# A change to a kernel

A Trainium2 kernel in raw Bass. Each change is traced through the code before it is run; then its result is given, and at the end why.

## The inputs

From the reference program:

~~~python
kernel_name = 'mk_decoder_postln_d1_seqx_r4_cc5b64'
~~~

The reference program's inputs, by name, type and shape:

~~~text
x: float32 [2, 1024, 256]
ctx_1024: float32 [2, 64, 256]
itok_BxSx64_0_2047: int32 [2, 1024, 64]
L0_attn_Wq: float32 [256, 128]
L0_attn_Wk: float32 [256, 128]
L0_attn_Wv: float32 [256, 256]
L0_attn_Wgk1: float32 [256, 16]
L0_attn_Wgk2: float32 [16, 128]
L0_attn_bgk2: float32 [128]
L0_attn_Wg: float32 [256, 256]
L0_attn_gnw: float32 [16]
L0_attn_Wo: float32 [256, 256]
L0_xattn_W_q: float32 [256, 256]
L0_xattn_W_kv_down: float32 [128, 256]
L0_xattn_W_kv_up: float32 [512, 128]
L0_xattn_W_out: float32 [256, 256]
L0_ffn_ln1_g: float32 [256]
L0_ffn_ln1_b: float32 [256]
L0_ffn_ln2_g: float32 [256]
L0_ffn_ln2_b: float32 [256]
L0_ffn_Wq: float32 [256, 256]
L0_ffn_bq: float32 [256]
L0_ffn_Wk: float32 [256, 256]
L0_ffn_bk: float32 [256]
L0_ffn_Wv: float32 [256, 256]
L0_ffn_bv: float32 [256]
L0_ffn_Wo: float32 [256, 256]
L0_ffn_bo: float32 [256]
L0_ffn_Wr: float32 [256, 8]
L0_ffn_br: float32 [8]
L0_ffn_e_w1: float32 [8, 256, 1024]
L0_ffn_e_b1: float32 [8, 1024]
L0_ffn_e_w2: float32 [8, 1024, 256]
L0_ffn_e_b2: float32 [8, 256]
~~~

## The kernel

This version passes the check below. Parts that the changes do not touch are left out, as marked.

~~~python
from contextlib import ExitStack
import concourse.bass as bass
from concourse import mybir
F32 = mybir.dt.float32
F32R = mybir.dt.float32r
BF16 = mybir.dt.bfloat16
I32 = mybir.dt.int32
ALU = mybir.AluOpType
ACT = mybir.ActivationFunctionType
AX = mybir.AxisListType
P = 128
B = 2
T = 1024
N = B * T
D = 256
KD = D // P
H = 16
HD = D // H
DK = 8
LOW = 16
NT = N // P
BLK = 512
NB = N // BLK
TB = BLK // P
NCTX = 64
# ... lines 26 to 31 left out
MASKED = -1e30
HG = P // HD
class Steps:
    def __init__(self, sem, names, before=()):
        self.sem, self.names, self.before = sem, list(names), ["start", *before]
        assert len(set(self.names)) == len(self.names)
    def at(self, name, i=0):
        if name in self.before:
            return self.before.index(name) + 1
        return len(self.before) + i * len(self.names) + self.names.index(name) + 1
    def rounds(self, i):
        return len(self.before) + i * len(self.names)
class Kernel:
# ... lines 45 to 48 left out
    def sb(self, ctx, name, shape, dt=F32):
        return ctx.enter_context(self.nc.sbuf_tensor(name, shape, dt))
    def sem(self, name):
        return self.top.enter_context(self.nc.semaphore(name))
    def steps(self, name, names, before=()):
        return Steps(self.sem(name), names, before)
# ... lines 55 to 57 left out
            self.PS = self.top.enter_context(nc.psum_tensor("PS", [P, 8, BLK], F32))
# ... lines 59 to 62 left out
            self.apart = self.sem("apart")
# ... lines 64 to 118 left out
        sb = lambda n, s, dt=F32: self.sb(c, n, s, dt)
# ... lines 120 to 125 left out
    def gla_setup(self, c):
        nc, a, PS, X, ident, G, R, Wvp = self.nc, self.a, self.PS, self.X, self.ident, self.G, self.headsum, self.Wvp
        sb = lambda n, s, dt=F32: self.sb(c, n, s, dt)
# ... lines 129 to 135 left out
        loads = [(self.Wq, "L0_attn_Wq"), (self.Wk, "L0_attn_Wk"), (self.Wgk1, "L0_attn_Wgk1"), (Wv, "L0_attn_Wv"),
                 (self.Wo, "L0_attn_Wo")]
        n_w = 16 * (len(loads) + 3)
        C = self.steps("g_c", ["zero", "zeror", "eps", "ident", "r1", "r2"])
        S = self.steps("g_pe", [n for k in range(NB) for n in (f"t{k}", f"g{k}")])
        V = self.steps("g_dve", [f"x0{k}" for k in range(NB)] + ["wv0", "wv1"] + [f"gn{k}" for k in range(NB)])
        A = self.steps("g_act", [n for k in range(NB) for n in (f"x1{k}", f"silu{k}")])
# ... lines 143 to 208 left out
        nc, PS, XT = self.nc, self.PS, self.XT
        sb = lambda n, s, dt=F32: self.sb(c, n, s, dt)
        lowT, z, az = sb("lowT", [LOW, BLK]), sb("z", [P, N]), sb("az", [P, N])
        S = self.steps("gg_pe", ["low", "q", "k", "z"])
        A = self.steps("gg_act", ["low", "z", "abs", "q", "exp"])
# ... lines 214 to 234 left out
                    e.wait_ge(A.sem, A.at("low", i))
# ... lines 236 to 241 left out
                    e.wait_ge(S.sem, S.at("low", i))
# ... lines 243 to 278 left out
    def gla_scan(self, c):
        nc, PS, XTp, Wvp = self.nc, self.PS, self.XTp, self.Wvp
        sb = lambda n, s, dt=F32: self.sb(c, n, s, dt)
        self.O = O = sb("O", [P, NT, D])
        with ExitStack() as c2:
            sb2 = lambda n, s, dt=F32: self.sb(c2, n, s, dt)
            kv, hs = sb2("kv", [P, 2, T]), sb2("hs", [P, 2, T])
            R, RW = 5, 3
# ... lines 287 to 293 left out
            C = self.steps("gs_pool", [f"qh{j}" for j in range(HD) if on_pool(j)])
# ... lines 295 to 334 left out
                        def turn(t):
                            e.wait_ge(A.sem, A.at("o3", i))
                            if t >= 2:
                                e.wait_ge(A.sem, A.at(f"tok{t - 2}", i))
                            for g in range(4):
                                last = e.transpose(PS[:, 6 + t % 2, g * P:(g + 1) * P], OT[:, g, t * P:(t + 1) * P], self.ident[:, :])
                            last.then_inc(S.sem, 1)
# ... lines 342 to 409 left out
    def gla_out(self, c):
        idxT, cid, win, L = self.idxT, self.cid, self.win, self.L
        nc, PS, X, O, G = self.nc, self.PS, self.X, self.O, self.G
        sb = lambda n, s, dt=F32: self.sb(c, n, s, dt)
# ... lines 414 to 417 left out
        A = self.steps("go_act", ["ogT1", "sd"])
# ... lines 419 to 421 left out
        R = 8
        assert NB * 4 * 4 == NCTX
        hot, cntT = sb("c_hot", [P, R, T], BF16), sb("c_cntT", [P, T])
        lc, none = sb("c_lc", [P, T // P, P]), sb("c_none", [P, T // P, P])
        CS = self.steps("cc_pe", [f"c{r}" for r in range(R)], before=["zero"])
        CS2 = self.steps("cc_pe2", ["turn"])
        CV = self.steps("cc_dve", [f"hot{r}" for r in range(R)])
# ... lines 429 to 479 left out
                    e.wait_ge(S.sem, S.at("turn", i))
# ... lines 481 to 485 left out
                e.wait_ge(CV2.sem, CV2.at("none"))
# ... lines 487 to 509 left out
                    e.wait_ge(S.sem, S.at("turn", i))
# ... lines 511 to 528 left out
                e.wait_ge(CS2.sem, CS2.at("turn"))
# ... lines 530 to 533 left out
                e.wait_ge(CV2.sem, CV2.at("none"))
# ... lines 535 to 539 left out
        sb = lambda n, s, dt=F32: self.sb(c, n, s, dt)
# ... lines 541 to 543 left out
        self.half = sb("c_half", [P, 2, HD])
# ... lines 545 to 555 left out
        self.C = self.steps("cs_pool", ["z1", "z2", "z3", "z4", "z5", "cid", "m16a", "half_a", "w1", "sa1", "m16b", "half_b", "w2", "sa2"])
# ... lines 557 to 561 left out
    def cross_constants(self, e):
        a, C, s_w, m16, half, win, selaug, cid = self.a, self.C, self.s_cw, self.m16, self.half, self.win, self.selaug, self.cid
# ... lines 564 to 574 left out
        sel = lambda t, op, fill, base, pattern, cm: e.affine_select(out=t, in_=t, compare_op=op, fill=fill, base=base,
                                                                     pattern=pattern, channel_multiplier=cm)
# ... lines 577 to 589 left out
    def cross_setup(self):
        nc, PS = self.nc, self.PS
        WqT, WoutT, Kblk, Vblk, half = self.WqT, self.WoutT, self.Kblk, self.Vblk, self.half
        wq, wout, up, down, ctx = self.wq, self.wout, self.up, self.down, self.ctx
        m16, idx, idxT, s_i, s_w, C = self.m16, self.idx, self.idxT, self.s_i, self.s_cw, self.C
# ... lines 595 to 670 left out
    def cross_blocks(self, c):
        nc, PS, X, L, ident = self.nc, self.PS, self.X, self.L, self.ident
        sb = lambda n, s, dt=F32: self.sb(c, n, s, dt)
# ... lines 674 to 677 left out
        Wq, K = parts("c_Wqp", [P, KD, D]), parts("c_Kp", [P, B, KD, HG, NCTX])
        Lr, identr = sb("c_Lr", [P, B, T // P, NCTX], F32R), sb("c_idr", [P, P], F32R)
# ... lines 680 to 685 left out
        VC = self.steps("cb_const", ["Whi", "Khi", "Wlo", "Klo", "L", "ident"])
# ... lines 687 to 694 left out
        def blocks(e, body):
# ... lines 696 to 698 left out
        with nc.Block() as block:
# ... lines 700 to 703 left out
            def _(e):
                e.sem_inc(S1.sem, 1)
                e.sem_inc(S2.sem, 1)
                def turn(m):
                    e.wait_ge(A1.sem, A1.at("xs", m))
                    self.transposes(e, xs, 0, (0, 1)).then_inc(S1.sem, 1)
# ... lines 710 to 720 left out
                def scores(m, b, i, t):
                    e.wait_ge(V1.sem, V1.at(f"m{t - 2}" if t >= 2 else "qlo1", m))
                    e.wait_ge(A1.sem, A1.at("q1", m))
                    for g in range(KD):
                        bank = PS[:, 2 * (t % 2) + g, :]
                        for n, (u, v) in enumerate(PASSES):
                            e.matmul(bank, qT[b][u][:, g, t * P:(t + 1) * P], K[v][:, b, g, :, :].rearrange("p h c -> p (h c)"),
                                     start=n == 0, stop=False)
                        last = e.matmul(bank, identr[:, :], Lr[:, b, i * TB + t, :].unsqueeze(1).broadcast_to((P, HG, NCTX)),
                                        start=False, stop=True)
                    last.then_inc(S1.sem, 1)
# ... lines 732 to 736 left out
                def exps(m, b, ks):
                    for k in ks:
# ... lines 739 to 744 left out
                        g, bank = k // 4, PS[:, 4 + k % 2, :]
# ... lines 746 to 755 left out
                        e.wait_ge(V2.sem, V2.at("o0", m))
# ... lines 757 to 764 left out
                    e.wait_ge(V2.sem, V2.at("o1", m))
# ... lines 766 to 790 left out
            def _(e):
# ... lines 792 to 796 left out
                    e.wait_ge(S1.sem, S1.at("turn", m))
                    e.activation(xT[0][:, 1, :], PS[:, 1, :], ACT.Copy).then_inc(A1.sem, 1)
                def q1(m, b):
# ... lines 800 to 822 left out
            def _(e):
# ... lines 824 to 835 left out
                    e.wait_ge(S1.sem, S1.at("turn", m))
# ... lines 837 to 845 left out
                    e.wait_ge(V1.sem, V1.at("q0", m))
                    for g in range(KD):
                        if g:
                            e.wait_ge(A1.sem, A1.at("q1", m))
# ... lines 850 to 852 left out
                def maximum(m, t):
                    e.wait_ge(S1.sem, S1.at(f"s{t}", m))
                    e.tensor_reduce(aug[:, t, NCTX:NCTX + H], s_banks(t).rearrange("p b (h c) -> p (b h) c", c=NCTX),
                                            AX.X, ALU.max, negate=True).then_inc(V1.sem, 1)
# ... lines 857 to 898 left out
    def self_attention(self, experts=True):
        nc = self.nc
        self.parts = nc.dram_tensor("qk_parts", (4, B * D, T), F32).ap()
# ... lines 902 to 917 left out
    def qkv(self, c):
        nc, a, PS, X, V_ = self.nc, self.a, self.PS, self.X, self.V
        sb = lambda n, s, dt=F32: self.sb(c, n, s, dt)
# ... lines 921 to 925 left out
        part = [sb(n, [P, KD, BLK], F32R) for n in ("f_qhi", "f_qlo", "f_khi", "f_klo")]
# ... lines 927 to 929 left out
        A = self.steps("f_act", ["hT1", "q", "k"])
# ... lines 931 to 934 left out
        with nc.Block() as block:
            @block.gpsimd
            def _(e):
                e.memset(V_[:, :, :, HD:2 * HD], 1.0).then_inc(s_z, 1)
# ... lines 939 to 957 left out
            def _(e):
# ... lines 959 to 964 left out
                with e.Fori(0, NB) as i:
                    e.wait_ge(S.sem, S.at("turn", i))
# ... lines 967 to 974 left out
            def _(e):
# ... lines 976 to 983 left out
                with e.Fori(0, NB) as i:
                    e.wait_ge(S.sem, S.at("turn", i))
                    e.tensor_copy(hT[:, 0, :], PS[:, 0, :]).then_inc(V.sem, 1)
                    norm(i + 1)
                    for n, (name, src) in enumerate((("q", qf), ("k", kf))):
                        hi, lo = part[2 * n], part[2 * n + 1]
                        e.wait_ge(A.sem, A.at(name, i))
                        e.wait_ge(s_st, 16 + 16 * 4 * i)
                        e.tensor_copy(hi[:, :, :], src[:, :, :]).then_inc(V.sem, 1)
                        e.wait_ge(V.sem, V.at(name + "hi", i))
                        e.tensor_tensor(lo[:, :, :], src[:, :, :], hi[:, :, :].bitcast(F32), ALU.subtract).then_inc(V.sem, 1)
                    e.wait_ge(S.sem, S.at("v", i))
                    e.wait_ge(s_z, 1)
                    e.tensor_tensor(V_[:, bass.ds(i * TB, TB), :, 0:HD], self.pair_banks(6).rearrange("p t (h d) -> p t h d", h=H),
                                           bv[:, :].rearrange("p (h d) -> p h d", h=H).unsqueeze(1).broadcast_to((P, TB, H, HD)), ALU.add).then_inc(V.sem, 1)
            @block.sync
            def _(e):
# ... lines 1001 to 1007 left out
                dst = self.parts.rearrange("q (b g p) t -> q b p g t", b=B, g=KD)
                with e.Fori(0, B) as b:
                    with e.Fori(0, T // BLK) as cc:
                        for n, name in enumerate(("qhi", "qlo", "khi", "klo")):
                            e.wait_ge(V.sem, V.at(name, b * 2 + cc))
                            e.dma_start(dst[n, b, :, :, bass.ds(cc * BLK, BLK)], part[n][:, :, :].bitcast(F32)).then_inc(s_st, 16)
                e.wait_ge(s_st, 16 + 16 * 4 * NB)
    def attend_buffers(self, c):
# ... lines 1016 to 1074 stand in the diff
        VC = self.steps("a_max", [f"c{u}" for u in range(NU)])
# ... lines 1076 to 1084 stand in the diff
            return 2 * ((p + 1 + slot) % 2)
        with nc.Block() as block:
# ... lines 1087 to 1118 stand in the diff
                    for slot, part in slots:
                        r = HALF * r2 + HD * slot
                        e.dma_start(dst[r:r + HD, :, cols].bitcast(F32), parts[part, n, r2, :, :, cols]).then_inc(sem, 16)
            def load_q(e, p, n, h):
                load_part(e, Q[p], ((0, 0), (1, 0), (3, 1)), n, h, (s_low, s_qh)[h][p])
            def load_k(e, p, n, h):
# ... lines 1125 to 1134 stand in the diff
                        e.wait_ge(SE.sem, SE.at(f"e{HIGH_KEYS}", g))
                        e.sem_inc(self.apart, 1)
                        load_k(e, p, g + 2, 1)
                        e.wait_ge(SE.sem, SE.at(f"e{HIGH}", g))
                        e.sem_inc(self.apart, 1)
                        load_q(e, p, g + 2, 1)
                        e.wait_ge(SE.sem, SE.at(f"e{NB_ - 1}", g))
                        e.sem_inc(self.apart, 1)
                        load_k(e, p, g + 2, 0)
                        load_q(e, p, g + 2, 0)
            @block.tensor
# ... lines 1146 to 1282 stand in the diff
                group(NG // 2 - 1, 0, next_two=False)
                group(NG // 2 - 1, 1, next_one=False, next_two=False)
# ... lines 1285 to 1291 stand in the diff
                e.sem_inc(AO.sem, 1)
# ... lines 1293 to 1299 stand in the diff
                def group(i, p, next_one=True):
# ... lines 1301 to 1310 stand in the diff
                            row_half(g + 1, 1 - p, 1 - ROWS_AT.index(b), p)
                with e.Fori(0, NG // 2 - 1) as i:
                    for p in range(2):
                        group(i, p)
                group(NG // 2 - 1, 0)
                group(NG // 2 - 1, 1, next_one=False)
            @block.vector
            def _(e):
                e.sem_inc(VC.sem, 1)
                e.sem_inc(VP.sem, 1)
                e.sem_inc(VR.sem, 1)
# ... lines 1322 to 1339 stand in the diff
                    e.wait_ge(VC.sem, VC.at(f"c{NU - 1}", m))
                    e.tensor_reduce(nm[:, :, :, :].rearrange("p r s q -> p (r s q)"), M[:, :, :, :, :].rearrange("p r s q k -> p (r s q) k"),
                                    AX.X, ALU.min).then_inc(VP.sem, 1)
                    e.wait_ge(VP.sem, VP.at("min", m))
                    e.tensor_copy(part_cols(0), nm[:, :, :, :]).then_inc(VP.sem, 1)
# ... lines 1345 to 1370 stand in the diff
                        group(i, p)
                group(NG // 2 - 1, 0, next_two=False)
                group(NG // 2 - 1, 1, next_one=False, next_two=False)
    def route_buffers(self, c):
        sb = lambda n, s, dt=F32: self.sb(c, n, s, dt)
        self.route_weights = (sb("r_Wo", [P, KD, D]), sb("r_bo", [P, D]), sb("r_g2", [P, D]), sb("r_b2", [P, D]),
                              sb("r_Wr", [P, KD, E]), sb("r_br", [P, E]), sb("r_eb2", [E, D]), self.sem("r_w"), 16 * 7)
    def load_route_weights(self, e):
        a, (Wo, bo, g2, b2, Wr, br, eb2, s_w, _) = self.a, self.route_weights
# ... lines 1380 to 1385 left out
        nc, a, PS, X, OT = self.nc, self.a, self.PS, self.X, self.OT
        sb = lambda n, s, dt=F32: self.sb(c, n, s, dt)
        NG4 = H // 4
        Wo, bo, g2, b2, Wr, br, eb2, s_w, n_w = self.route_weights
        os_, rec, on, onT = sb("r_os", [P, NG4, BLK]), sb("r_rec", [P, TB, H]), sb("r_on", [P, TB, D]), sb("r_onT", [P, KD, BLK])
# ... lines 1391 to 1582 left out
        sb = lambda n, s, dt=F32: self.sb(c, n, s, dt)
# ... lines 1584 to 1603 left out
    def split_next_weights(self, e, i, p, k):
# ... lines 1605 to 1607 left out
        part = slice(h * raw.shape[1] // 2, (h + 1) * raw.shape[1] // 2)
# ... lines 1609 to 1615 left out
    def experts(self, c):
        nc, a, PS, X = self.nc, self.a, self.PS, self.X
        sb = lambda n, s, dt=F32: self.sb(c, n, s, dt)
# ... lines 1619 to 1627 left out
        A = self.steps("x_act", [f"g{f}" for f in fs], ["b1"])
# ... lines 1629 to 1631 left out
        with nc.Block() as block:
            @block.sync
            def _(e):
# ... lines 1635 to 1640 left out
                dst = self.out.rearrange("b (t p) d -> p (b t) d", p=P)
# ... lines 1642 to 1758 left out
~~~

## The check

Each version is built for the chip and then run in the instruction-level simulator with its race detector on. The run must end, and the outputs must be finite and agree with the reference within bounds. A version can fail by a data race, a semaphore race, a deadlock, NaN or inf, wrong values, a read of memory that it has not written, or a refusal by the build. The simulator fills memory that was never written with NaN and refuses most reads of bytes that still belong to an earlier tile. The race detector takes semaphore waits and drains, with what follows from them, as order. Queue order serves between TensorE's matmuls and transposes, except in the row-tile case below; on another engine it does not order a compute instruction's write after an earlier compute instruction's read, whatever the distance. It also counts as data races, when nothing orders them, two engines on one PSUM bank and 32-partition quadrant, reads included; two matmuls from different row tiles of one tiling mode into one bank and quadrant; and two Pool instructions in which different Q7 cores both read or both write the same 16 partitions, the cores being counted from each operand's start partition. A wait on an engine's compute instruction covers its earlier compute instructions. Most reads of SBUF or PSUM bytes last written under another tensor's name are refused, padding included.

## Change 1, to the kernel above

~~~diff
--- before.py
+++ after.py
@@ -1016,59 +1016,65 @@
         sb = lambda n, s, dt=F32: self.sb(c, n, s, dt)
         self.Q = [sb(f"aQ{p}", [P, 2, T], F32R) for p in range(2)]
         self.K = [sb(f"aK{p}", [P, 2, T], F32R) for p in range(2)]
-        self.identr, self.maskq, self.maskk = sb("a_idr", [P, P], F32R), sb("a_mq", [P, P], F32R), sb("a_mk", [P, P], F32R)
+        self.identr, self.maskq = sb("a_idr", [P, P], F32R), sb("a_mq", [P, P], F32R)
+        self.ident2, self.maskq2 = sb("a_id2", [P, 2, P], F32R), sb("a_mq2", [P, 2, P], F32R)
     AUG = 2 * HD
     HALF = P // 2
     def attend_constants(self, e, s):
-        for t in (self.identr[:, :], self.maskq[:, :], self.maskk[:, :], self.Q[0][:, :, :], self.Q[1][:, :, :],
+        for t in (self.identr[:, :], self.maskq[:, :], self.Q[0][:, :, :], self.Q[1][:, :, :],
                   self.K[0][:, :, :], self.K[1][:, :, :]):
             e.memset(t.bitcast(F32), 0.0).then_inc(s, 1)
-        e.wait_ge(s, 7)
+        e.wait_ge(s, 6)
         sel = lambda t, op, fill, pattern, cm: e.affine_select(out=t[:, :], in_=t[:, :], compare_op=op, fill=fill, base=0,
                                                                pattern=pattern, channel_multiplier=cm).then_inc(s, 1)
         sel(self.identr, ALU.not_equal, 1.0, [[-1, P]], 1)
         sel(self.maskq, ALU.is_ge, MASKED, [[-1, P]], 1)
-        sel(self.maskk, ALU.is_ge, MASKED, [[1, P]], -1)
-        e.wait_ge(s, 10)
+        e.wait_ge(s, 8)
         for p in range(2):
             for r in (self.AUG, self.AUG + self.HALF):
                 e.memset(self.K[p][r:r + 2, 0, :].bitcast(F32), 1.0).then_inc(s, 1)
                 e.memset(self.K[p][r:r + 4, 1, :].bitcast(F32), 1.0).then_inc(s, 1)
-        e.wait_ge(s, 18)
+        e.wait_ge(s, 16)
         for p in range(2):
             for r in (self.AUG, self.AUG + self.HALF):
                 e.memset(self.K[p][r:r + 2, 1, :].bitcast(F32), 0.0).then_inc(s, 1)
-        e.wait_ge(s, 22)
+        e.wait_ge(s, 20)
     def attend(self, c):
         nc, PS, V_, OT, Q, K = self.nc, self.PS, self.V, self.OT, self.Q, self.K
         sb = lambda n, s, dt=F32: self.sb(c, n, s, dt)
         NG, NK, G4, HALF, AUG = B * H // 4, T // P, 4, self.HALF, self.AUG
-        NQ = T // BLK
-        assert NQ == 2 and TB == 4
+        assert T // BLK == 2 and TB == 4
         Vs = [sb(f"aV{p}", [P, NK, G4, 2 * HD]) for p in range(2)]
-        Pb = [sb(f"aP{r}", [P, G4, BLK]) for r in range(2)]
-        ORD = (3, 1, 2, 0)
-        M, nm = sb("a_M", [P, 2, 2, NK, 5]), sb("a_nm", [P, 2, 2, NK])
+        Pb, P2 = [sb(f"aP{r}", [P, G4, BLK]) for r in range(2)], sb("aP2", [P, 2, BLK])
+        ORD = (2, 0, 1, 3)
+        M, nm = sb("a_M", [P, 2, 2, NK, 4]), sb("a_nm", [P, 2, 2, NK])
         nmp = sb("a_nmp", [P, NK, P], F32R)
         part_cols = lambda part: nmp[:, :, :].rearrange("p q (r c) -> p r c q", r=2)[:, :, AUG + part:AUG + part + 4:2, :]
         parts = self.parts.rearrange("q (n s r2 r) t -> q n r2 r s t", s=2, r2=2, r=HD)
-        UNITS = [("diag", 1, 0), ("diag", 1, 1), ("three", 1, 0), ("three", 1, 1), ("two", 1, None)]
-        UNITS += [("full", ORD[o] + TB, s) for o in range(4) for s in range(2)]
-        UNITS += [("diag", 0, 0), ("diag", 0, 1), ("three", 0, 0), ("three", 0, 1), ("two", 0, None)]
+        high = [("q3", 1, 0), ("q3", 1, 1), ("q2", 1, 0), ("q2", 1, 1), ("q1", 1, None)]
+        full = [("full", t, s) for t in range(TB, NK) for s in range(2)]
+        low = [("q3", 0, 0), ("q3", 0, 1), ("q2", 0, 0), ("q2", 0, 1), ("q1", 0, None)]
+        UNITS = high + full + low
         NU, AHEAD = len(UNITS), 3
-        FIRST_KLOW = UNITS.index(("full", ORD[0] + TB, 0))
-        FIRST_QLOW = UNITS.index(("diag", 0, 0))
-        QUADS = [("diag", 1), ("three", 1), ("two", 1), (0, 1), (1, 1), (2, 1), (3, 1), ("diag", 0), ("three", 0), ("two", 0)]
-        BANKS = [(k, j) for k, (kind, _) in enumerate(QUADS) for j in range(2 if kind == "two" else G4)]
-        NB_ = len(BANKS)
-        last_bank = [max(b for b, u in enumerate(BANKS) if u[0] == k) for k in range(len(QUADS))]
+        FIRST_FULL, FIRST_LOW = len(high), len(high) + len(full)
+        QUADS = [("k0", 1), ("k1", 1), ("k2", 1), (0, 1), (1, 1), (2, 1), (3, 1), ("k0", 0), ("k1", 0), ("k2", 0)]
+        BANKS = [(k, j) for k, (kind, _) in enumerate(QUADS) for j in range(2 if kind == "k2" else G4)]
+        NB_, NQD = len(BANKS), len(QUADS)
+        last_bank = [max(b for b, u in enumerate(BANKS) if u[0] == k) for k in range(NQD)]
         HIGH_KEYS, HIGH = last_bank[2], last_bank[6]
         assert NU == 18 and NB_ == 36
-        CHUNKS = {3: 2, 12: 3, 20: 3, 28: 0, 29: 0, 30: 0, 31: 0, 38: 0}
-        TURN_AT, ROWS_AT = 31, (33, 34)
+        diagonal = [k for k, (kind, _) in enumerate(QUADS) if kind in ("k0", "k1", "k2")]
+        buf = {k: P2 for k, (kind, _) in enumerate(QUADS) if kind == "k2"}
+        for n, k in enumerate(k for k in range(NQD) if k not in buf):
+            buf[k] = Pb[n % 2]
+        before_in_buf = {k: next(x for x in [*range(k - 1, -1, -1), *range(NQD - 1, k - 1, -1)] if buf[x] is buf[k]) for k in range(NQD)}
+        UNIT_AT = {3: 3, 4: 4, **{FIRST_FULL + n: 6 + 2 * n for n in range(8)}, 13: 22, 14: 23, 15: 25, 16: 26, 17: 28, 18: 30, 19: 33, 20: 37}
+        TURN_AT, ROWS_AT = 31, (31, 32)
+        PV_AT = [7, 11, 13, 15, 19, 23, 27, 33, 37, 38]
         SE = self.steps("a_e", [f"e{b}" for b in range(NB_)])
-        SC = self.steps("a_c", [f"c{u}" for u in range(NU)] + ["T"])
-        SP = self.steps("a_pv", [f"pv{k}" for k in range(len(QUADS))], before=[f"none{k}" for k in range(len(QUADS))])
+        SC = self.steps("a_c", [f"c{u}" for u in range(NU)])
+        ST = self.steps("a_turn", ["T"])
+        SP = self.steps("a_pv", [f"pv{k}" for k in range(NQD)], before=[f"none{k}" for k in range(NQD)])
         A = self.steps("a_p", [f"p{b}" for b in range(NB_)])
         AO = self.steps("a_o1", ["o1"])
         AR = self.steps("a_ar", ["high", "low"])
@@ -1076,9 +1082,9 @@
         VP = self.steps("a_parts", ["min", "hi", "lo"])
         VR = self.steps("a_vr", ["high", "low"])
         VO = self.steps("a_o0", ["o0"], before=["none"])
-        C0 = self.steps("a_zero", ["nmp", "M"])
-        CZ = self.steps("a_z", ["high", "low"])
-        CV = self.steps("a_vs", ["vs"])
+        C0 = self.steps("a_zero", ["nmp", "M", "vs0"])
+        C = self.steps("a_pool", ["vs", "s0", "t1", "s1", "s2", "zhigh", "s7", "t8", "s8", "s9", "zlow"])
+        s_two = self.sem("a_two")
         s_kh, s_qh, s_low = ([self.sem(f"a_{w}{p}") for p in range(2)] for w in ("kh", "qh", "low"))
         n_half = 16 * 6
         def ring(p, slot):
@@ -1087,32 +1093,69 @@
             @block.gpsimd
             def _(e):
                 e.sem_inc(C0.sem, 1)
-                e.sem_inc(CZ.sem, 1)
-                e.sem_inc(CV.sem, 1)
+                e.sem_inc(C.sem, 1)
                 self.load_route_weights(e)
                 e.memset(nmp[:, :, :].bitcast(F32), 0.0).then_inc(C0.sem, 1)
                 e.memset(M[:, :, :, :, :], -MASKED).then_inc(C0.sem, 1)
-                e.tensor_copy(Vs[0][:, :, :, :], V_[:, 0:NK, 0:G4, :]).then_inc(CV.sem, 1)
-                def values_of(g, p):
+                e.wait_ge(C0.sem, C0.at("M"))
+                e.tensor_copy(Vs[0][:, :, :, :], V_[:, 0:NK, 0:G4, :]).then_inc(C0.sem, 1)
+                e.wait_ge(C0.sem, C0.at("vs0"))
+                def after(name, g):
+                    n = C.names.index(name)
+                    e.wait_ge(C.sem, C.at(C.names[n - 1], g if n else g - 1))
+                def values_next(g, p):
                     n = g + 1
-                    e.wait_ge(SP.sem, SP.at("pv9", g - 1))
-                    e.wait_ge(CZ.sem, CZ.at("low", g - 1))
+                    e.wait_ge(SP.sem, SP.at(f"pv{NQD - 1}", g - 1))
+                    after("vs", g)
                     e.sem_inc(self.apart, 1)
-                    e.tensor_copy(Vs[1 - p][:, :, :, :], V_[:, bass.ds((n // 4) * NK, NK), bass.ds((n % 4) * G4, G4), :]).then_inc(CV.sem, 1)
+                    e.tensor_copy(Vs[1 - p][:, :, :, :], V_[:, bass.ds((n // 4) * NK, NK), bass.ds((n % 4) * G4, G4), :]).then_inc(C.sem, 1)
+                def triangle(g, k):
+                    kind, x = QUADS[k][0], buf[k]
+                    if kind == "k0":
+                        blocks = [x[:, :, 0:P]]
+                    elif kind == "k1":
+                        blocks = [x[:, :, 0:P], x[:, :, 3 * P:4 * P]]
+                    else:
+                        blocks = [x[:, :, :].rearrange("p j (s n) -> p (j s) n", s=2)[:, :, 0:P]]
+                    e.wait_ge(A.sem, A.at(f"p{last_bank[k]}", g))
+                    after(f"t{k}" if kind == "k1" else f"s{k}", g)
+                    e.sem_inc(self.apart, 1)
+                    for n, y in enumerate(blocks):
+                        if n:
+                            e.wait_ge(C.sem, C.at(f"t{k}", g))
+                            e.sem_inc(self.apart, 1)
+                        e.affine_select(out=y, in_=y, compare_op=ALU.is_ge, fill=0.0, base=0, pattern=[[0, G4], [1, P]],
+                                        channel_multiplier=-1).then_inc(C.sem, 1)
+                def zero_rows(g, p, h):
+                    e.wait_ge(SE.sem, SE.at(f"e{HIGH if h else NB_ - 1}", g))
+                    after("zhigh" if h else "zlow", g)
+                    e.sem_inc(self.apart, 1)
+                    for r in (AUG, AUG + HALF):
+                        last = e.memset(Q[p][r:r + 4, :, h * BLK:(h + 1) * BLK].bitcast(F32), 0.0)
+                    last.then_inc(C.sem, 1)
+                def group(i, p, next_one=True, next_two=True):
+                    g = i * 2 + p
+                    if next_one:
+                        values_next(g, p)
+                    else:
+                        e.sem_inc(C.sem, 1)
+                    for k in diagonal[:3]:
+                        triangle(g, k)
+                    if next_two:
+                        zero_rows(g, p, 1)
+                    else:
+                        e.sem_inc(C.sem, 1)
+                    for k in diagonal[3:]:
+                        triangle(g, k)
+                    if next_two:
+                        zero_rows(g, p, 0)
+                    else:
+                        e.sem_inc(C.sem, 1)
                 with e.Fori(0, NG // 2 - 1) as i:
                     for p in range(2):
-                        g = i * 2 + p
-                        values_of(g, p)
-                        for cols, name, b in ((slice(BLK, T), "high", HIGH), (slice(0, BLK), "low", NB_ - 1)):
-                            e.wait_ge(SE.sem, SE.at(f"e{b}", g))
-                            if name == "high":
-                                e.wait_ge(CV.sem, CV.at("vs", g + 1))
-                            else:
-                                e.wait_ge(CZ.sem, CZ.at("high", g))
-                            e.sem_inc(self.apart, 1)
-                            e.memset(Q[p][AUG:AUG + 4, :, cols].bitcast(F32), 0.0)
-                            e.memset(Q[p][AUG + HALF:AUG + HALF + 4, :, cols].bitcast(F32), 0.0).then_inc(CZ.sem, 1)
-                values_of(NG - 2, 0)
+                        group(i, p)
+                group(NG // 2 - 1, 0, next_two=False)
+                group(NG // 2 - 1, 1, next_one=False, next_two=False)
             def load_part(e, dst, slots, n, h, sem):
                 cols = slice(h * BLK, (h + 1) * BLK)
                 for r2 in range(2):
@@ -1125,10 +1168,16 @@
                 load_part(e, K[p], ((0, 2), (1, 3), (3, 2)), n, h, (s_low, s_kh)[h][p])
             @block.sync
             def _(e):
-                for p in range(2):
-                    for h in (1, 0):
-                        load_k(e, p, p, h)
-                        load_q(e, p, p, h)
+                for h in (1, 0):
+                    load_k(e, 0, 0, h)
+                    load_q(e, 0, 0, h)
+                for r2 in range(2):
+                    for h in range(2):
+                        for src, dst in ((self.identr, self.ident2), (self.maskq, self.maskq2)):
+                            e.dma_start(dst[HALF * r2:HALF * (r2 + 1), h, :].bitcast(F32), src[HALF * h:HALF * (h + 1), :].bitcast(F32)).then_inc(s_two, 16)
+                for h in (1, 0):
+                    load_k(e, 1, 1, h)
+                    load_q(e, 1, 1, h)
                 with e.Fori(0, NG // 2 - 1) as i:
                     for p in range(2):
                         g = i * 2 + p
@@ -1146,137 +1195,166 @@
             def _(e):
                 e.sem_inc(SE.sem, 1)
                 e.sem_inc(SC.sem, 1)
-                e.sem_inc(SP.sem, 1 + len(QUADS))
+                e.sem_inc(ST.sem, 1)
+                e.sem_inc(SP.sem, 1 + NQD)
                 tile = lambda t: slice(t * P, (t + 1) * P)
-                def chunk(q, u, r2, m, slot, p, loads):
-                    kind, h, s = UNITS[u]
-                    R, bank = slice(HALF * r2, HALF * r2 + HALF), PS[:, ring(p, slot) + r2, :]
-                    if u == 0 and r2 == 1:
-                        e.wait_ge(s_kh[q], loads)
-                        e.wait_ge(s_qh[q], loads)
-                    if u == FIRST_KLOW and r2 == 1:
-                        e.wait_ge(s_low[q], 2 * loads)
-                    if kind == "full":
-                        last = e.matmul(bank, Q[q][R, s, tile(h)], K[q][R, s, 0:BLK], start=True, stop=True)
-                    elif kind == "diag":
-                        for o in range(4):
-                            t = TB * h + ORD[o]
-                            e.matmul(bank[:, tile(o)], Q[q][R, s, tile(t)], K[q][R, s, tile(t)], start=o == 0, stop=False)
-                        last = e.matmul(bank.rearrange("p (c n) -> p c n", c=4), self.identr[:, :],
-                                        self.maskq[:, :].unsqueeze(1).broadcast_to((P, 4, P)), start=False, stop=True)
-                    elif kind == "three":
-                        k0 = h * BLK
-                        e.matmul(bank[:, 0:3 * P], Q[q][R, s, tile(TB * h + 3)], K[q][R, s, k0:k0 + 3 * P], start=True, stop=True)
-                        last = e.matmul(bank[:, 3 * P:4 * P], Q[q][R, s, tile(TB * h + 1)], K[q][R, s, k0:k0 + P], start=True, stop=True)
-                    else:
-                        k0 = h * BLK
-                        for s in range(2):
-                            last = e.matmul(bank[:, 2 * P * s:2 * P * (s + 1)], Q[q][R, s, tile(TB * h + 2)], K[q][R, s, k0:k0 + 2 * P], start=True, stop=True)
-                    if r2 == 0:
-                        last.then_inc(SC.sem, 1)
+                rows_of = lambda r2: slice(HALF * r2, HALF * r2 + HALF)
                 def ring_free(m, u):
-                    if u >= 2:
-                        e.wait_ge(VC.sem, VC.at(f"c{u - 2}", m))
+                    if u == 0:
+                        e.wait_ge(VC.sem, VC.at(f"c{NU - 2}", m - 1))
                     elif u == 1:
+                        e.wait_ge(VC.sem, VC.at("c0", m))
+                    elif u == 2:
                         e.wait_ge(AR.sem, AR.at("low", m - 1))
                         e.wait_ge(VR.sem, VR.at("low", m - 1))
                     else:
-                        e.wait_ge(VC.sem, VC.at(f"c{NU - 1}", m - 1))
+                        e.wait_ge(VC.sem, VC.at(f"c{u - 2}", m))
+                def unit_full(u, r2, q, slot, p):
+                    kind, t, s = UNITS[u]
+                    last = e.matmul(PS[:, ring(p, slot) + r2, :], Q[q][rows_of(r2), s, tile(t)], K[q][rows_of(r2), s, 0:BLK], start=True, stop=True)
+                    if r2 == 0:
+                        last.then_inc(SC.sem, 1)
+                def unit_diagonal(u, q, slot, p):
+                    kind, h, s = UNITS[u]
+                    bank = [PS[:, ring(p, slot) + r2, :] for r2 in range(2)]
+                    k0 = h * BLK
+                    def scores(r2, c0, s, t, w):
+                        R = rows_of(r2)
+                        e.matmul(bank[r2][:, c0:c0 + w], Q[q][R, s, tile(t)], K[q][R, s, k0:k0 + w], start=c0 == 0, stop=False)
+                    def mask(r2, part, cols):
+                        R = rows_of(r2)
+                        n = cols.shape[1]
+                        return e.matmul(cols, self.ident2[R, part, :], self.maskq2[R, part, :].unsqueeze(1).broadcast_to((HALF, n, P)), start=False, stop=part == 1)
+                    quarters = [x.rearrange("p (c n) -> p c n", n=P) for x in bank]
+                    if kind == "q3":
+                        for r2 in (1, 0):
+                            scores(r2, 0, s, TB * h + 3, 4 * P)
+                        cols = [x[:, 3:4, :] for x in quarters]
+                    elif kind == "q2":
+                        for r2 in (1, 0):
+                            scores(r2, 0, s, TB * h + 2, 3 * P)
+                        for r2 in (1, 0):
+                            scores(r2, 3 * P, s, TB * h, P)
+                        cols = [x[:, 2:4, :] for x in quarters]
+                    else:
+                        for s in range(2):
+                            for r2 in (1, 0):
+                                scores(r2, 2 * P * s, s, TB * h + 1, 2 * P)
+                        cols = [x[:, 1:4:2, :] for x in quarters]
+                    for part in range(2):
+                        for r2 in (1, 0):
+                            last = mask(r2, part, cols[r2])
+                    last.then_inc(SC.sem, 1)
                 def turn(m, slot, p):
                     e.wait_ge(VP.sem, VP.at("lo", m))
                     for qt in range(NK):
                         last = e.matmul(PS[:, ring(p, slot) + qt // TB, tile(qt % TB)], nmp[:, qt // TB * TB + ORD.index(qt % TB), :], self.identr[:, :],
                                         start=True, stop=True)
-                    last.then_inc(SC.sem, 1)
+                    last.then_inc(ST.sem, 1)
                 def scores(b, q, m, first=False):
                     k, j = BANKS[b]
                     kind, h = QUADS[k]
-                    bank, r2 = PS[:, 4 + b % 3, :], j % 2
-                    R, q0 = slice(HALF * r2, HALF * r2 + HALF), h * BLK
+                    bank, R, s = PS[:, 4 + b % 3, :], rows_of(j % 2), j // 2
+                    q0 = h * BLK
                     if b in (0, HIGH + 1):
                         e.wait_ge(AR.sem, AR.at("low" if b else "high", m))
                         e.wait_ge(VR.sem, VR.at("low" if b else "high", m))
                     if not first:
                         e.wait_ge(A.sem, A.at(f"p{(b - 3) % NB_}", m if b >= 3 else m - 1))
-                    if kind == "diag":
-                        for o in range(TB):
-                            t = TB * h + o
-                            e.matmul(bank[:, tile(o)], K[q][R, j // 2, tile(t)], Q[q][R, j // 2, tile(t)], start=o == 0, stop=False)
-                        last = e.matmul(bank.rearrange("p (c n) -> p c n", c=4), self.identr[:, :],
-                                        self.maskk[:, :].unsqueeze(1).broadcast_to((P, 4, P)), start=False, stop=True)
-                    elif kind == "three":
-                        e.matmul(bank[:, P:BLK], K[q][R, j // 2, tile(TB * h)], Q[q][R, j // 2, q0 + P:q0 + BLK], start=True, stop=True)
-                        last = e.matmul(bank[:, 0:P], K[q][R, j // 2, tile(TB * h + 2)], Q[q][R, j // 2, q0 + 3 * P:q0 + BLK], start=True, stop=True)
-                    elif kind == "two":
+                    if kind == "k1":
+                        e.matmul(bank[:, 0:3 * P], K[q][R, s, tile(TB * h + 1)], Q[q][R, s, q0 + P:q0 + BLK], start=True, stop=True)
+                        last = e.matmul(bank[:, 3 * P:BLK], K[q][R, s, tile(TB * h + 3)], Q[q][R, s, q0 + 3 * P:q0 + BLK], start=True, stop=True)
+                    elif kind == "k2":
                         for s in range(2):
-                            last = e.matmul(bank[:, 2 * P * s:2 * P * (s + 1)], K[q][R, s, tile(TB * h + 1)], Q[q][R, s, q0 + 2 * P:q0 + BLK], start=True, stop=True)
+                            last = e.matmul(bank[:, 2 * P * s:2 * P * (s + 1)], K[q][R, s, tile(TB * h + 2)], Q[q][R, s, q0 + 2 * P:q0 + BLK], start=True, stop=True)
                     else:
-                        last = e.matmul(bank, K[q][R, j // 2, tile(kind)], Q[q][R, j // 2, q0:q0 + BLK], start=True, stop=True)
+                        last = e.matmul(bank, K[q][R, s, tile(TB * h if kind == "k0" else kind)], Q[q][R, s, q0:q0 + BLK], start=True, stop=True)
                     last.then_inc(SE.sem, 1)
-                def pv(k, half, p, m):
+                def pv(k, p, m):
                     kind, h = QUADS[k]
-                    end = (k == len(QUADS) - 1 or QUADS[k + 1][1] != h)
-                    if half == 0:
+                    if k in diagonal:
+                        e.wait_ge(C.sem, C.at(f"s{k}", m))
+                    else:
                         e.wait_ge(A.sem, A.at(f"p{last_bank[k]}", m))
-                        if k == 0:
-                            e.wait_ge(CV.sem, CV.at("vs", m))
-                            e.wait_ge(VO.sem, VO.at("o0", m - 1))
-                        elif k == 7:
-                            e.wait_ge(AO.sem, AO.at("o1", m))
-                    if kind == "diag":
-                        moves = [(TB * h + o, o * P, o * P, P) for o in ((0, 1), (2, 3))[half]]
-                    elif kind == "three":
-                        moves = [((TB * h, P, P, 3 * P), (TB * h + 2, 0, 3 * P, P))[half]]
-                    elif kind == "two":
-                        moves = [(TB * h + 1, None, 2 * P, 2 * P)]
+                    if k == 0:
+                        e.wait_ge(VO.sem, VO.at("o0", m - 1))
+                    elif k == diagonal[3]:
+                        e.wait_ge(AO.sem, AO.at("o1", m))
+                    if kind == "k1":
+                        moves = ((TB * h + 1, 0, P, 3 * P), (TB * h + 3, 3 * P, 3 * P, P))
+                    elif kind == "k2":
+                        moves = ((TB * h + 2, None, 2 * P, 2 * P),)
                     else:
-                        moves = [(kind, half * 2 * P, half * 2 * P, 2 * P)]
+                        moves = ((TB * h if kind == "k0" else kind, 0, 0, BLK),)
                     for kt, src, dst, w in moves:
                         for j in range(G4):
-                            x = Pb[k % 2][:, j, src:src + w] if src is not None else Pb[k % 2][:, j % 2, (j // 2) * w:(j // 2 + 1) * w]
+                            x = buf[k][:, j, src:src + w] if src is not None else buf[k][:, j % 2, (j // 2) * w:(j // 2 + 1) * w]
                             last = e.matmul(PS[32 * j:32 * j + 32, 7, dst:dst + w], Vs[p][:, kt, j, :], x,
-                                            start=kind == "diag" and dst == 0, stop=end, skip_group_check=True)
-                    if half == 1 or kind == "two":
-                        last.then_inc(SP.sem, 1)
+                                            start=kind == "k0", stop=k in (6, NQD - 1), skip_group_check=True)
+                    last.then_inc(SP.sem, 1)
+                def warm(n):
+                    for _ in range(n):
+                        e.matmul(PS[:, 7, :].rearrange("p (c n) -> p c n", n=P), self.identr[:, :], self.identr[:, :].unsqueeze(1).broadcast_to((P, 4, P)), start=True, stop=True)
+                def unit(u, q, slot, p):
+                    if UNITS[u][0] == "full":
+                        for r2 in (1, 0):
+                            unit_full(u, r2, q, slot, p)
+                    else:
+                        unit_diagonal(u, q, slot, p)
+                e.wait_ge(s_two, 16 * 8)
                 for u in range(NU):
+                    if u == 0:
+                        e.wait_ge(s_kh[0], n_half)
+                        e.wait_ge(s_qh[0], n_half)
+                    if u == FIRST_FULL:
+                        e.wait_ge(s_low[0], 2 * n_half)
                     if u >= 2:
-                        ring_free(0, u)
-                    for r2 in (1, 0):
-                        chunk(0, u, r2, 0, u - AHEAD, 1, n_half)
-                turn(0, NU - AHEAD, 1)
+                        e.wait_ge(VC.sem, VC.at(f"c{u - 2}", 0))
+                    unit(u, 0, u - AHEAD, 1)
+                    if u >= AHEAD:
+                        warm(2)
                 for u in range(AHEAD):
                     ring_free(1, u)
-                    for r2 in (1, 0):
-                        chunk(1, u, r2, 1, NU - AHEAD + 1 + u, 1, n_half)
+                    if u == 0:
+                        e.wait_ge(s_kh[1], n_half)
+                        e.wait_ge(s_qh[1], n_half)
+                    unit(u, 1, NU - AHEAD + u + (u > 0), 1)
+                    if u == 0:
+                        turn(0, NU - AHEAD + 1, 1)
                 for b in range(3):
                     scores(b, 0, 0, True)
                 def group(i, p, next_one=True, next_two=True):
                     g = i * 2 + p
-                    def next_chunk(u, r2):
-                        m, uu = (g + 1, u) if u < NU else (g + 2, u - NU)
-                        if r2 == 1:
-                            ring_free(m, uu)
-                            if uu == 0:
-                                e.wait_ge(CZ.sem, CZ.at("high", g))
-                            if uu == FIRST_QLOW:
-                                e.wait_ge(CZ.sem, CZ.at("low", g - 1))
-                        chunk(1 - p if u < NU else p, uu, r2, m, u - AHEAD + (u >= NU), p, n_half * (i + 1 + (p == 1 or u >= NU)))
-                    c = 2 * AHEAD
                     for b in range(3, NB_ + 3):
                         if b < NB_:
                             scores(b, p, g)
                         elif next_one:
                             scores(b - NB_, 1 - p, g + 1)
-                        for _ in range(CHUNKS.get(b, 1)):
-                            if next_one and c < 2 * NU or next_two and c < 2 * (NU + AHEAD):
-                                next_chunk(c // 2, 1 - c % 2)
-                            c += 1
+                        for n, at in UNIT_AT.items():
+                            if n < NU and not next_one or n >= NU and not next_two:
+                                continue
+                            m, u, q = (g + 1, n, 1 - p) if n < NU else (g + 2, n - NU, p)
+                            slot = n - AHEAD + (n > NU)
+                            if b == at:
+                                ring_free(m, u)
+                                if u == 0:
+                                    e.wait_ge(s_kh[q], n_half * (i + 2))
+                                    e.wait_ge(s_qh[q], n_half * (i + 2))
+                                    e.wait_ge(C.sem, C.at("zhigh", g))
+                                elif u == FIRST_FULL:
+                                    e.wait_ge(s_low[q], 2 * n_half * (i + 1 + p))
+                                elif u == FIRST_LOW:
+                                    e.wait_ge(C.sem, C.at("zlow", g - 1))
+                                if UNITS[u][0] == "full":
+                                    unit_full(u, 1, q, slot, p)
+                                else:
+                                    unit_diagonal(u, q, slot, p)
+                            elif b == at + 1 and UNITS[u][0] == "full":
+                                unit_full(u, 0, q, slot, p)
                         if b == TURN_AT and next_one:
-                            turn(g + 1, NU - AHEAD, p)
-                        for k in range(len(QUADS)):
-                            if 0 <= b - last_bank[k] - 2 < (1 if QUADS[k][0] == "two" else 2):
-                                pv(k, b - last_bank[k] - 2, p, g)
-                    assert c == 2 * (NU + AHEAD)
+                            turn(g + 1, NU - AHEAD + 1, p)
+                        if b in PV_AT:
+                            pv(PV_AT.index(b), p, g)
                 with e.Fori(0, NG // 2 - 1) as i:
                     for p in range(2):
                         group(i, p)
@@ -1285,7 +1363,7 @@
             def rows(q, r2, h, p):
                 r = AUG + HALF * r2
                 return (Q[q][r:r + 4, :, h * BLK:(h + 1) * BLK],
-                        PS[r:r + 4, ring(p, NU - AHEAD) + h, :].unsqueeze(1).broadcast_to((4, 2, BLK)))
+                        PS[r:r + 4, ring(p, NU - AHEAD + 1) + h, :].unsqueeze(1).broadcast_to((4, 2, BLK)))
             @block.scalar
             def _(e):
                 e.sem_inc(A.sem, 1)
@@ -1293,7 +1371,7 @@
                 e.sem_inc(AR.sem, 1)
                 def row_half(m, q, h, p):
                     if h:
-                        e.wait_ge(SC.sem, SC.at("T", m))
+                        e.wait_ge(ST.sem, ST.at("T", m))
                     e.activation(*rows(q, 0, h, p), ACT.Copy).then_inc(AR.sem, 1)
                 row_half(0, 0, 1, 1)
                 row_half(0, 0, 0, 1)
@@ -1301,10 +1379,10 @@
                     g = i * 2 + p
                     for b, (k, j) in enumerate(BANKS):
                         if j == 0:
-                            e.wait_ge(SP.sem, SP.at(f"pv{(k - 2) % len(QUADS)}", g if k >= 2 else g - 1))
+                            e.wait_ge(SP.sem, SP.at(f"pv{before_in_buf[k]}", g if before_in_buf[k] < k else g - 1))
                         e.wait_ge(SE.sem, SE.at(f"e{b}", g))
-                        e.activation(Pb[k % 2][:, j, :], PS[:, 4 + b % 3, :], ACT.Exp).then_inc(A.sem, 1)
-                        if b == last_bank[7]:
+                        e.activation(buf[k][:, j, :], PS[:, 4 + b % 3, :], ACT.Exp).then_inc(A.sem, 1)
+                        if b == PV_AT[6] + 2:
                             e.wait_ge(SP.sem, SP.at("pv6", g))
                             e.activation(OT[:, g, BLK:2 * BLK], PS[:, 7, :], ACT.Copy).then_inc(AO.sem, 1)
                         if next_one and b in ROWS_AT:
@@ -1322,18 +1400,18 @@
                 e.sem_inc(VO.sem, 2)
                 e.wait_ge(C0.sem, C0.at("M"))
                 def maximum(m, u, slot, p):
-                    kind, h, s = UNITS[u]
+                    kind, t, s = UNITS[u]
                     pair = PS[:, ring(p, slot):ring(p, slot) + 2, :]
-                    quarters = pair.rearrange("p b (c n) -> p b c n", c=4)
                     if kind == "full":
-                        o = ORD.index(h - TB)
-                        dst, src = M[:, :, s, TB + o, (o + 1) % 2], pair
-                    elif kind == "diag":
-                        dst, src = M[:, :, s, TB * h:TB * h + TB, 3], quarters
-                    elif kind == "three":
-                        dst, src = M[:, :, s, :, :].rearrange("p r q k -> p r (q k)")[:, :, 5 * TB * h:5 * TB * h + 7:2], quarters
+                        o = ORD.index(t - TB)
+                        dst, src = M[:, :, s, TB + o, min(o, 1)], pair
+                    elif kind == "q3":
+                        dst, src = M[:, :, s, TB * t + ORD.index(3), 0], pair
+                    elif kind == "q2":
+                        dst = M[:, :, s, :, :].rearrange("p r q k -> p r (q k)")[:, :, 4 * TB * t + 1:4 * TB * t + 5]
+                        src = pair.rearrange("p b (c n) -> p b c n", c=4)
                     else:
-                        dst, src = M[:, :, :, TB * h + 2, 0], pair.rearrange("p b (c n) -> p b c n", c=2)
+                        dst, src = M[:, :, :, TB * t + ORD.index(1), 0], pair.rearrange("p b (c n) -> p b c n", c=2)
                     e.wait_ge(SC.sem, SC.at(f"c{u}", m))
                     e.tensor_reduce(dst, src, AX.X, ALU.max, negate=True).then_inc(VC.sem, 1)
                 def max_parts(m):
@@ -1345,26 +1423,27 @@
                     e.wait_ge(VP.sem, VP.at("hi", m))
                     e.tensor_tensor(part_cols(1), nm[:, :, :, :], part_cols(0).bitcast(F32), ALU.subtract).then_inc(VP.sem, 1)
                 def row_halves(m, q, p):
-                    e.wait_ge(SC.sem, SC.at("T", m))
+                    e.wait_ge(ST.sem, ST.at("T", m))
                     for h in (1, 0):
                         e.tensor_copy(*rows(q, 1, h, p)).then_inc(VR.sem, 1)
+                def over_the_border(m, q, p, next_two):
+                    max_parts(m)
+                    if next_two:
+                        maximum(m + 1, 0, NU - AHEAD, p)
+                    row_halves(m, q, p)
+                    if next_two:
+                        for u in range(1, AHEAD):
+                            maximum(m + 1, u, NU - AHEAD + 1 + u, p)
                 for u in range(NU):
                     maximum(0, u, u - AHEAD, 1)
-                max_parts(0)
-                row_halves(0, 0, 1)
-                for u in range(AHEAD):
-                    maximum(1, u, NU - AHEAD + 1 + u, 1)
+                over_the_border(0, 0, 1, True)
                 def group(i, p, next_one=True, next_two=True):
                     g = i * 2 + p
                     if next_one:
                         for u in range(AHEAD, NU):
                             maximum(g + 1, u, u - AHEAD, p)
-                        max_parts(g + 1)
-                        row_halves(g + 1, 1 - p, p)
-                    if next_two:
-                        for u in range(AHEAD):
-                            maximum(g + 2, u, NU - AHEAD + 1 + u, p)
-                    e.wait_ge(SP.sem, SP.at("pv9", g))
+                        over_the_border(g + 1, 1 - p, p, next_two)
+                    e.wait_ge(SP.sem, SP.at(f"pv{NQD - 1}", g))
                     e.tensor_copy(OT[:, g, 0:BLK], PS[:, 7, :]).then_inc(VO.sem, 1)
                 with e.Fori(0, NG // 2 - 1) as i:
                     for p in range(2):
~~~

### Trace

1. The hunks in order.
 - Buffers: `a_mk` leaves. `a_id2`, `a_mq2`, `aP2` enter. `a_M` goes from 5 to 4 slots.
 - Constants: the counts become 6, 8, 16, 20.
 - Tables: `UNITS`, `QUADS`, `ORD`, `buf`, `UNIT_AT`, `PV_AT`. The turn gets its own semaphore `ST`.
 - Pool: the steps `C` replace `CZ` and `CV`, and triangles are zeroed after the exp.
 - Sync: eight DMAs on `s_two`, and group 1 loads later.
 - Tensor: `unit_full`, `unit_diagonal`, `pv`, `warm`, and a new order for units and the turn.
 - Scalar: waits through `before_in_buf`, and `o1` moves to b = 29.
 - Vector: `maximum` gets new destinations, and unit 0 of the next group comes before `row_halves`.

2. Constants. Six memsets give 6, two selects 8, eight memsets of ones 16, four of zeros 20. Each printed wait equals its count. Callers of `s` are left out.

3. `ident2` and `maskq2`. Who writes them first? Sync sends 2 × 2 × 2 = 8 DMAs, and tensor does `e.wait_ge(s_two, 16 * 8)` before any unit. For each row half, part h holds rows 64h to 64h+63 of the source, so parts 0 and 1 sum to identity.T @ mask. Scores and masks for one bank now use the same 64-row tile (`rows_of(r2)`), so no two row tiles meet in one bank. Closed.

4. Diagonal units. q3: tile 3 on 512 columns, mask on quarter 3. q2: tile 2 on three quarters, tile 0 on the fourth, masks on quarters 2 and 3. q1: tile 1 per s, masks on 1 and 3. `start=c0 == 0` clears the bank's bits, so a later column range overwrites and the mask adds, as the Trainium skill's PSUM page states for trn2. The increment sits on the last r2 = 0 mask, and matmuls complete in program order.

5. `M`. ORD = (2, 0, 1, 3). q2 writes flat 1..4 from the base, which is tile 2 in k = 1, 2, 3 and tile 0 in k = 0. Full units write k = `min(o, 1)`: tile 2 in k 0, the others in k 1. q3 and q1 write k 0. No cell is written twice in a group, and unused ones hold +1e30. Unit 0 of m+1 writes `M` after `e.wait_ge(VP.sem, VP.at("min", m))`, so the reduction's read is past.

6. Score ring. Slots: unit 16 at 13, unit 17 at 14, next unit 0 at 15, turn 16, unit 1 at 17, unit 2 at 18. Unit 0 waits c16 (same pair as 13). The turn waits `lo`, which follows c17. Unit 1 waits c0 of m. Unit 2 waits both row copies of the turn. The next group's unit 3 alternates again, since p flips. Closed.

7. Exp buffers. Banks end at 3, 7, 9, 13, 17, 21, 25, 29, 33, 35. Pb0 serves k 0, 3, 5, 7; Pb1 serves 1, 4, 6, 8; P2 serves 2 and 9. k = 3 starts at bank 10 and waits pv0, issued at b = 7. k = 8 starts at 30 and waits pv6 (b = 27). The next group's k = 0 waits pv7 (b = 33) and k = 1 waits pv8 (b = 37). No cycle appears. `o1` at 29 waits pv6, and pv7 at 33 waits `o1`.

8. Triangles. k0 block 0, k1 blocks at 0 and 3P, k2 the first P of each 256: each is a diagonal block, kept where query ≥ key. The P2 view has steps 512 and 256, so (j s) merges. Other coverage: key tile 1 for queries 1..3, tile 2 for 2..3, tile 3 for 3. An acausal score above the maximum is selected away; overflow would need a gap of about 88, which nothing printed suggests.

9. The count of `C`: vs, s0, t1, s1, s2, zhigh, s7, t8, s8, s9, zlow = 11 per group. For g = 0, `C.at("zlow", -1)` = 1 − 11 + 10 + 1 = 1, met by the start. In groups 0..5 every step is preceded by a wait for its predecessor (`after(...)`, or for s1 and s8 the wait for `t{k}` in `triangle`), so increments stay in order.

10. Is that chain kept in the tail? `group(NG // 2 - 1, 0, next_two=False)` is g = 6. After `triangle(6, 2)`, whose `affine_select` carries `.then_inc(C.sem, 1)` for s2, the next line on Pool is the `else` arm `e.sem_inc(C.sem, 1)` for zhigh. No `after("zhigh", 6)` stands between, since it lives inside `zero_rows`. Numbers: `C.at("s2", 6)` = 1 + 66 + 4 + 1 = 72, zhigh is 73. Before the select finishes `C` is 71.

11. Can the bare increment come first? The Trainium skill's PSUM page separates engine instructions from sequencer-only semaphore operations: the sequencer waits only for dispatch of earlier instructions, so such an increment can fire while they are in flight. Thus `C` can go 71 → 72 by the bare increment while the select still writes `P2`. Tensor's `pv(2, p, 6)` does `e.wait_ge(C.sem, C.at("s2", 6))`, a wait for 72 that either increment can meet.

12. Does another wait save it? `pv` on a diagonal k waits only on `C`. The A wait is in the other branch. The next Pool wait, `after("s7", 6)`, comes behind the increment. It recurs: s9(6) followed by zlow(6) and vs(7), then s2(7) and s9(7). At s9(6) = 66 + 11 = 77, two bare increments follow the select. The old code had no such filler increments on Pool.

13. Other places. Loads: unit 0 waits `n_half * (i + 2)` and FIRST_FULL `2 * n_half * (i + 1 + p)`; both match the loads sent. `Vs[p]` is covered, since s0(g) follows vs(g) and vs0. `warm` writes bank 7 before any PV and nothing reads it. Net growth is about 5.5 KB per partition; the total cannot be formed.

14. Weighing. The main loop closes everywhere. The filler increments in groups 6 and 7 are not ordered with the select's increment, independent of timing. The consequence on `P2` would be a data race, but the semaphore fault is its cause and should be reported first. The remaining doubt is whether the checker treats a bare increment as following the select. The forecast is a semaphore race on `C` in group 6.

Verdict before the run: it fails with a semaphore race (chance of passing: 17 in 100).

### Result

The version failed with a semaphore race.

~~~text
SemaphoreRace: PE (I-5246) waits for semaphore $168 a_pool >= 72, which can be met by Pool (I-3810) (incremented it to 72) and also by Pool (I-3811) (incremented it to 73): on hardware the wait may pass after either.
~~~

## Trying a fix

Steps 10 to 12 found it: `C.at("s2", 6)` is 72, and the filler for zhigh (I-3811, to 73) is not held behind the select of I-3810, so PE's wait at I-5246 may pass on either. Each of the three fillers, zlow and vs included, needs its predecessor's wait.

~~~diff
--- before.py
+++ after.py
@@ -1139,4 +1139,5 @@
                         values_next(g, p)
                     else:
+                        after("vs", g)
                         e.sem_inc(C.sem, 1)
                     for k in diagonal[:3]:
@@ -1145,4 +1146,5 @@
                         zero_rows(g, p, 1)
                     else:
+                        after("zhigh", g)
                         e.sem_inc(C.sem, 1)
                     for k in diagonal[3:]:
@@ -1151,4 +1153,5 @@
                         zero_rows(g, p, 0)
                     else:
+                        after("zlow", g)
                         e.sem_inc(C.sem, 1)
                 with e.Fori(0, NG // 2 - 1) as i:
~~~

Pool now waits for 72 before raising `C` to 73, and for 77 before zlow(6), so each filler is ordered after the increments that tensor's wait counts. The totals stay at 11 per group and each new wait names a step already issued, so no deadlock or space cost arises. The remaining risk is a second fault hidden by this one, in the rebuilt ring, the exp buffers or the numbers; the recount of the printed lines finds none. Chance of passing: 85 in 100.

The patched version passed the check.

The pass confirms the fillers as the fault; it does not test the three waits one by one, and the patched version was not run on a chip. The patch cures the fault and gives up no part of the change. "Each of the three fillers" needing its predecessor's wait is false for vs: with the patch zlow(6) already waits for s9(6), and zlow(6) and vs(7) are bare increments in Pool's order with no engine instruction between them, so `after("vs", g)` is more order than needed.

## Why change 1 failed

An increment that a wait did not count is safe when it is ordered after the wait, or after the increments that the wait counted; a bare filler right behind a select had neither. The message shows that rule at work, and the Trainium skill's PSUM page gives the mechanism: a sequencer-only increment waits for dispatch, not completion. Before the change Pool had no fillers in its tail, which ended with `values_of(NG - 2, 0)`. A chip could be harmed too (not run): `pv` could read `P2` while the triangle is still being zeroed.

The trace in hindsight. The forecast was right. Steps 10 and 11 decided it, with step 9 supplying the count, and they hold. Step 12 adds the same pattern at s9(6), s2(7) and s9(7), of which the message names none; the patched version puts a wait before each filler. One detail of step 1 is false: `o1` does not move to b = 29. The old condition `b == last_bank[7]` was already 29, and `PV_AT[6] + 2` is 29 too, so only the expression changed. The forecast does not rest on it. Two details of step 12 are false as well: `pv` waits also for `o0` at k = 0 and for `o1` at k = 7, and the next Pool wait after the filler is the one on `A` in `triangle`, before `after("s7", 6)`. Neither changes the case of `pv(2, p, 6)`, since none of these waits orders the filler after the select. Step 8's remark that nothing printed suggests an overflow is a guess about the scores, and step 13 leaves the space total open; the patched version's check settles both for the simulator. The result settles step 14's doubt: the checker does not count a bare Pool increment as following the earlier select.

To carry over. When a shared step semaphore gets filler increments for work skipped in the last groups, check that each bare `sem_inc` is ordered after the increments that a wait on that semaphore counts, or after that wait itself. The wait for the previous step that the skipped work carried is one way to keep that order. A sequencer-only increment can overtake the completion increment of the engine instruction before it.
